# A change to a kernel

A Trainium2 kernel in raw Bass for eight cores. Each change is traced through the code before it is run; then its result is given, and at the end why.

## The inputs

From the reference program:

~~~python
kernel_name = 'mk_sandwich_d1_jaxref_1024_4a10fc'
def setup_inputs(seed: int = 0):
    np.random.seed(seed)
    _w = jnp.asarray
    def _L0_attn_setup():
        import jax, jax.numpy as jnp
        import numpy as np
        B, S, HID = (4, 1024, 1024)
        H, D = (16, 64)
        NEG_INF = -10000000000.0
        def rope_alternate(inputs, position, min_timescale=1.0, max_timescale=10000.0):
            d = inputs.shape[-1]
            half = d // 2
            fraction = 2.0 * jnp.arange(half, dtype=jnp.float32) / d
            timescale = min_timescale * (max_timescale / min_timescale) ** fraction
            sinusoid = position[:, :, None, None] / timescale
            sin, cos = (jnp.sin(sinusoid), jnp.cos(sinusoid))
            first, second = jnp.split(inputs, 2, axis=-1)
            return jnp.concatenate([(first * cos - second * sin).astype(inputs.dtype), (second * cos + first * sin).astype(inputs.dtype)], axis=-1)
        key = jax.random.key(seed)
        k1, k2, k3 = jax.random.split(key, 3)
        x = jax.random.normal(k1, (B, S, HID), dtype=jnp.float32)
        wqkv = jax.random.normal(k2, (HID, 3 * H * D), dtype=jnp.float32) * (1.0 / np.sqrt(HID))
        wo = jax.random.normal(k3, (H * D, HID), dtype=jnp.float32) * (1.0 / np.sqrt(H * D))
        return {'x': x, 'wqkv': wqkv, 'wo': wo}
    _L0_attn_in = _L0_attn_setup()
    def _L0_ffn_setup():
        import jax, jax.numpy as jnp
        import numpy as np
        HIDDEN = 1024
        INNER = 4096
        def _weight_quant(w):
            scale = 1.0 / jnp.clip(jnp.mean(jnp.abs(w)), 1e-05)
            wq = jnp.clip(jnp.round(w * scale), -1.0, 1.0) / scale
            return w + jax.lax.stop_gradient(wq - w)
        def _act_quant(x):
            scale = 127.0 / jnp.clip(jnp.max(jnp.abs(x), axis=-1, keepdims=True), 1e-05)
            xq = jnp.clip(jnp.round(x * scale), -128.0, 127.0) / scale
            return x + jax.lax.stop_gradient(xq - x)
        def _bitlinear(x, w):
            return jnp.einsum('bsi,oi->bso', _act_quant(x), _weight_quant(w))
        key = jax.random.key(seed)
        k0, k1, k2, k3 = jax.random.split(key, 4)
        x = jax.random.normal(k0, (4, 2048, HIDDEN), dtype=jnp.float32)
        w_gate = jax.random.normal(k1, (INNER, HIDDEN), dtype=jnp.float32) / np.sqrt(HIDDEN)
        w_up = jax.random.normal(k2, (INNER, HIDDEN), dtype=jnp.float32) / np.sqrt(HIDDEN)
        w_down = jax.random.normal(k3, (HIDDEN, INNER), dtype=jnp.float32) / np.sqrt(INNER)
        return {'x': x, 'w_gate': w_gate, 'w_up': w_up, 'w_down': w_down}
    _L0_ffn_in = _L0_ffn_setup()
    _d = {
        "L0_attn_x": _L0_attn_in["x"],
        "L0_attn_wqkv": _L0_attn_in["wqkv"],
        "L0_attn_wo": _L0_attn_in["wo"],
        "L0_ffn_w_gate": _L0_ffn_in["w_gate"],
        "L0_ffn_w_up": _L0_ffn_in["w_up"],
        "L0_ffn_w_down": _L0_ffn_in["w_down"],
    }
    _x0 = _d["L0_attn_x"]
    _d["L0_attn_x"] = jax.random.normal(jax.random.fold_in(jax.random.key(seed), 1), (4, 4096, 1024), dtype=_x0.dtype)
    del _x0
    return _d
~~~

## The kernel

This version passes the check below. Parts that the changes do not touch are left out, as marked.

~~~python
import numpy as np
import ml_dtypes
from contextlib import ExitStack
import concourse.bass as bass
import concourse.mybir as mybir
from concourse.bass_utils import run_bass_kernel_spmd
F32 = mybir.dt.float32
BF16 = mybir.dt.bfloat16
FP8 = mybir.dt.float8e4
AF = mybir.ActivationFunctionType
ALU = mybir.AluOpType
AX = mybir.AxisListType.X
B, S, DM, H, DH, INNER = 4, 4096, 1024, 16, 64, 4096
NT = 2048
NKB = S // 128
EPS = 1e-5
MAGIC = 12582912.0
PI = 3.14159274
C1 = 6.28125
C2 = 0.0019353071795864769
# ... lines 21 to 26 stand in the diff
    M_ORDER += chunks[:3] + ([(s_ - 1, None)] if s_ else []) + chunks[3:]
M_ORDER += [(3, None)]
NM = len(M_ORDER)
NG = 40
def rows_at(h, s_):
    return NM * h + M_ORDER.index((s_, None)) + 1
def group(n):
# ... lines 34 to 49 stand in the diff
    x_h = nc.dram_tensor("xp", [S, DM], F32, kind="ExternalInput")
    wk_h = nc.dram_tensor("wk", [DM, DM], F32, kind="ExternalInput")
    wq_h = nc.dram_tensor("wq", [DM, DM], F32, kind="ExternalInput")
    wv_h = nc.dram_tensor("wv", [DM, DM], F32, kind="ExternalInput")
    wo_h = nc.dram_tensor("wo", [DM, DM], F32, kind="ExternalInput")
    wg_h = nc.dram_tensor("wgt", [DM, INNER], F32, kind="ExternalInput")
    wu_h = nc.dram_tensor("wut", [DM, INNER], F32, kind="ExternalInput")
    wd_h = nc.dram_tensor("wdt", [INNER, DM], F32, kind="ExternalInput")
    mask_h = nc.dram_tensor("masks", [128, 512], BF16, kind="ExternalInput")
    pos_h = nc.dram_tensor("pos", [128, 1024], F32, kind="ExternalInput")
    frac_h = nc.dram_tensor("frac", [128, 1], F32, kind="ExternalInput")
    idn_h = nc.dram_tensor("ident", [128, 128], BF16, kind="ExternalInput")
    zero_h = nc.dram_tensor("zeros", [2, NT], BF16, kind="ExternalInput")
    out_h = nc.dram_tensor("out", [NT, DM], F32, kind="ExternalOutput")
# ... lines 64 to 74 stand in the diff
    acc = esP.enter_context(nc.psum_tensor("acc", [128, 512], F32))
    mp = [esP.enter_context(nc.psum_tensor("mp%d" % i, [128, 512], F32))
          for i in range(3)]
    esP.close()
    esP = ExitStack()
    esP.enter_context(nc.psum_tensor("sp_acc", [128, 2560], F32))
    mt = [esP.enter_context(nc.psum_tensor("mt%d" % i, [128, 1024], BF16))
          for i in range(3)]
    esP.close()
    lp = es.enter_context(nc.psum_tensor("lp", [128, 2048], F32))
    cp = es.enter_context(nc.psum_tensor("cp", [128, 1024], F32))
    dp = es.enter_context(nc.psum_tensor("dp", [128, 1024], F32))
    def sbuf(stack, name, shape, dt):
# ... lines 88 to 96 stand in the diff
    cc = sbuf(es, "cc", [128, 2], F32)
    esW = ExitStack()
    wt = sbuf(esW, "wt", [128, 2 * 2048], F32)
    esW.close()
    woS = sbuf(es, "woS", [128, 8 * 1024], BF16)
    esA = ExitStack()
    wkS = sbuf(esA, "wkS", [128, 8 * 1024], BF16)
    wqS = sbuf(esA, "wqS", [128, 8 * 1024], BF16)
    wvS = sbuf(esA, "wvS", [128, 8 * 1024], BF16)
    xin = sbuf(esA, "xin", [128, 4 * 1024], F32)
    xn = sbuf(esA, "xn", [128, 4 * 1024], BF16)
    xnT = sbuf(esA, "xnT", [128, 2 * 4096], BF16)
# ... lines 109 to 126 left out
    wgS = sbuf(es, "wgS", [128, 8 * 4096], FP8)
    wuS = sbuf(es, "wuS", [128, 8 * 4096], FP8)
    wdS = sbuf(es, "wdS", [128, 32 * 1024], FP8)
    w8S = [wgS, wuS, wdS]
# ... lines 131 to 141 stand in the diff
    nm = sbuf(esB, "nm", [128, 4], F32)
    tri = sbuf(esB, "tri", [128, 4 * 66], BF16)
    esB.close()
# ... lines 145 to 169 left out
    esC.close()
    def sem(name):
# ... lines 172 to 183 stand in the diff
    d_wt = [sem("d_wt0"), sem("d_wt1")]
    d_wu = [sem("d_wu0"), sem("d_wu1")]
# ... lines 186 to 191 stand in the diff
    d_wo = sem("d_wo")
    d_ct = [sem("d_ct0"), sem("d_ct1")]
# ... lines 194 to 197 left out
    g_cst = sem("g_cst")
# ... lines 199 to 202 left out
    g_kb = sem("g_kb")
    g_w8 = sem("g_w8")
    g_cn = sem("g_cn")
    g_r1 = sem("g_r1")
    g_r2 = sem("g_r2")
    g_r3 = sem("g_r3")
# ... lines 209 to 214 stand in the diff
    s_silu = sem("s_silu")
    s_qt = sem("s_qt")
    v_mv = sem("v_mv")
    v_xn = sem("v_xn")
    v_kr = sem("v_kr")
    v_qr = sem("v_qr")
    v_rot = sem("v_rot")
    v_wsum = sem("v_wsum")
    v_wsc = sem("v_wsc")
    v_m = sem("v_m")
    v_hl = sem("v_hl")
    v_rl = sem("v_rl")
# ... lines 227 to 236 left out
    v_dr = sem("v_dr")
    v_out = sem("v_out")
# ... lines 239 to 245 stand in the diff
    t_o = sem("t_o")
    t_g = sem("t_g")
    t_u = sem("t_u")
    t_dn = sem("t_dn")
    def weight_src(n):
        wi, r = divmod(n, 16)
        if wi < 2:
            src = w_in[wi].ap()[(r // 2) * 128:(r // 2 + 1) * 128,
                                (r % 2) * 2048:(r % 2 + 1) * 2048]
        else:
            src = w_in[2].ap()[r * 256:(r + 1) * 256, :].rearrange(
                "(a p) f -> p a f", p=128)
        return src, wi, r * 2048
    def wt_half(n):
        if n < 32:
            return wt[:, (n % 2) * 2048:(n % 2 + 1) * 2048]
# ... lines 262 to 282 stand in the diff
            e.wait_ge(v_rot, n + 1)
            if r < 4:
                dst = bass.AP(kt_h, g * 256 * S + c * 512,
                              [[S, 128], [128 * S, 2], [1, 512]])
                src = bass.AP(kst, p * 1024, [[4096, 128], [512, 2], [1, 512]])
            else:
                dst = bass.AP(qt_h, g * 256 * NT + c * 256,
                              [[NT, 128], [128 * NT, 2], [1, 256]])
                src = bass.AP(kst, p * 1024, [[4096, 128], [512, 2], [1, 256]])
            e.dma_start(dst, src).then_inc(d_ks[p], 16)
        for t in range(4):
# ... lines 294 to 309 stand in the diff
            e.wait_ge(d_ks[p], 16 * 2 * NCH)
# ... lines 311 to 317 stand in the diff
            if h >= 3:
                e.wait_ge(t_pv, NG * (h - 2))
            for half in range(2):
                r0 = (2 * g + half) * 128 + j * 32
                e.dma_start(kT[b][half * 32:half * 32 + 32, :],
                            kt_h.ap()[r0:r0 + 32, :]).then_inc(d_k[b], 16)
                e.dma_start(qT[b][half * 32:half * 32 + 32, :],
                            qt_h.ap()[r0:r0 + 32, :]).then_inc(d_k[b], 16)
            e.dma_start(qT[b][64:66, :], zero_h.ap()).then_inc(d_k[b], 16)
        def load_v(p):
# ... lines 328 to 346 stand in the diff
            e.dma_start(rb[:], bass.AP(rl_h, h * NT, [[0, 64], [1, NT]])
                        ).then_inc(d_rb, 16)
        def store_ctx(h):
            e.wait_ge(g_cn, h + 1)
# ... lines 351 to 362 stand in the diff
            sums(h, 1)
            if h > 0:
# ... lines 365 to 370 stand in the diff
                load_v(h // 2 + 2)
        spread(H - 1)
        store_ctx(H - 1)
        e.wait_ge(d_ctx, 16 * H)
# ... lines 375 to 385 left out
        for i in range(-1, 18):
# ... lines 387 to 404 left out
            if 0 <= i < 16:
                if i >= 2:
                    e.wait_ge(t_dn, i - 1)
                for qh in range(4):
                    e.wait_ge(v_hq, 4 * i + qh + 1)
                    e.dma_start_transpose(
                        bass.AP(hqT, (i % 2) * 4096 + qh * 1024,
                                [[8192, 128], [128, 8], [1, 128]]),
                        hq[:, qh * 1024:(qh + 1) * 1024]).then_inc(d_hqT, 16)
        e.wait_ge(d_out[0], 16 * 8)
        e.wait_ge(d_out[1], 16 * 8)
# ... lines 416 to 422 stand in the diff
            e.dma_start(bass.AP(w_s, 0, [[8192, 128], [1024, 8], [1, 1024]]),
                        w.ap().rearrange("(a p) f -> p a f", p=128)
                        ).then_inc(done, 16)
        load_wx(wk_h, wkS, d_wk)
        def rstd(n, mv, o, rs, done):
            e.tensor_scalar(rs[:, o + 1:o + 2], mv[:, o + 1:o + 2], EPS, None,
                            ALU.add).then_inc(g_ve, 1)
            e.wait_ge(g_ve, n + 1)
            e.tensor_tensor(rs[:, o:o + 1], rs[:, o + 1:o + 2], cc[:, 0:1],
                            ALU.pow).then_inc(done, 1)
# ... lines 433 to 439 left out
        for i in range(2):
            a = ang[:, i * 1024:(i + 1) * 1024]
            e.tensor_scalar(a, pos[:], inv[:, 0:1], i * PI / 2, ALU.mult,
                            ALU.add).then_inc(g_an, 1)
            e.wait_ge(g_an, 6 * i + 1)
            e.tensor_scalar(trn[:], a, 0.15915494309189535, MAGIC, ALU.mult,
                            ALU.add).then_inc(g_an, 1)
            e.wait_ge(g_an, 6 * i + 2)
            e.tensor_scalar(tq[:], trn[:], -MAGIC, -C1, ALU.add,
                            ALU.mult).then_inc(g_an, 1)
            e.wait_ge(g_an, 6 * i + 3)
            e.tensor_tensor(a, a, tq[:], ALU.add).then_inc(g_an, 1)
            e.wait_ge(g_an, 6 * i + 4)
            e.tensor_scalar(tq[:], trn[:], -MAGIC, -C2, ALU.add,
                            ALU.mult).then_inc(g_an, 1)
            e.wait_ge(g_an, 6 * i + 5)
            e.tensor_tensor(a, a, tq[:], ALU.add).then_inc(g_an, 1)
# ... lines 457 to 462 left out
        e.wait_ge(t_v, NKB)
        e.wait_ge(s_ve, NKB)
        e.wait_ge(v_rot, 8 * NCH)
        for p in range(4):
# ... lines 467 to 475 stand in the diff
        def load_w(n):
            src = weight_src(n)[0]
# ... lines 478 to 493 stand in the diff
        def divide(h):
# ... lines 495 to 506 stand in the diff
            ternary(3 * h + 1)
            ternary(3 * h + 2)
        e.dma_start(bass.AP(woS, 0, [[8192, 128], [1024, 8], [1, 1024]]),
                    wo_h.ap().rearrange("(p r) f -> r p f", r=128)
                    ).then_inc(d_wo, 16)
        divide(H - 1)
        e.wait_ge(d_ctx, 16 * H)
        for i in range(-1, 18):
# ... lines 515 to 521 left out
            if 0 <= k < 16:
# ... lines 523 to 526 left out
                e.drain()
                e.tensor_tensor(rs3[:, 2:3], rs3[:, 1:2], cc[:, 0:1],
                                ALU.pow)
                e.drain()
                e.tensor_tensor(rs3[:, 0:1], rs3[:, 2:3], sdv[:, o:o + 1],
                                ALU.mult).then_inc(g_r3, 1)
    def program_scalar(e):
        def load_w(n):
            if n >= 2:
                e.wait_ge(s_ws, n - 1)
            e.dma_start(wt_half(n), weight_src(n)[0]).then_inc(d_wt[n % 2], 16)
        def weight_sum(n):
            e.wait_ge(d_wt[n % 2], 16 * (n // 2 + 1))
# ... lines 540 to 547 stand in the diff
            e.dma_start(val_h.ap()[:, t * 1040:(t + 1) * 1040],
                        vst[:, p * 1040:(p + 1) * 1040]).then_inc(d_vs[p], 16)
        def values(t):
            p, j = t % 2, t % 4
            e.wait_ge(t_v, t + 1)
            if t >= 2:
# ... lines 554 to 564 stand in the diff
                         ang[:, i * 1024:(i + 1) * 1024],
# ... lines 566 to 575 left out
        e.wait_ge(g_cst, 1)
# ... lines 577 to 588 stand in the diff
            if h >= 2:
                e.wait_ge(g_cn, h - 1)
            e.activation(st[h % 2][0:65, s_ * 512:(s_ + 1) * 512],
# ... lines 592 to 597 stand in the diff
            e.wait_ge(t_qk, n + 1)
            if n >= 3:
                e.wait_ge(t_pv, n - 2)
            e.activation(
                bass.AP(pt, (n % 3) * 1024 + o,
                        [[3072, 128], [512, 2], [1, 512 - o]]),
                bass.AP(sp, (n % 2) * 1024 + o,
                        [[2048, 128], [512, 2], [1, 512 - o]]),
# ... lines 606 to 611 stand in the diff
            for c in range(8):
# ... lines 613 to 625 left out
    def program_vector(e):
        def stats(t):
# ... lines 628 to 635 left out
            e.drain()
# ... lines 637 to 661 stand in the diff
                e.wait_ge(t_q, 4 * c + j + 1)
# ... lines 663 to 672 stand in the diff
            e.tensor_tensor(a, fs, cs, ALU.mult)
            e.tensor_tensor(b, sf, sn, ALU.mult).then_inc(read, 1)
            if n >= 4:
                e.wait_ge(d_ks[p], 16 * (n // 4))
            e.drain()
# ... lines 678 to 682 left out
            e.drain().then_inc(v_rot, 1)
# ... lines 684 to 686 left out
        for c in range(NCH):
            for r in range(8):
                if c + 1 < NCH and r % 2 == 0:
                    stats(4 * (c + 1) + r // 2)
                if c == 0 and r == 0:
                    e.wait_ge(d_tab, 16 * 32)
# ... lines 693 to 717 stand in the diff
            e.wait_ge(t_m, n + 1)
            if c is None:
                e.tensor_copy(qT[h % 3][64:66, i * 512:(i + 1) * 512],
                              mt[n % 3][64:66, 0:512]).then_inc(v_m, 1)
            else:
                j, s_ = i % 4, i // 4
                w = 512 if i % 2 or c < i // 2 else 256
                if i % 4 == 0 and c == 0:
                    e.drain()
                e.reduce_max(mc[:, j * 8 + c:j * 8 + c + 1],
                             mp[n % 3][:, 0:w], axis=AX).then_inc(v_m, 1)
                if j == 3 and c == i // 2:
                    e.drain()
                    for a in range(2):
                        e.reduce_max(
# ... lines 733 to 735 left out
                            axis=AX, negate=True)
                    e.drain()
                    e.tensor_copy(bass.AP(tri, 64, [[264, 128], [66, 4]]),
                                  nm[:])
                    e.drain()
                    e.tensor_tensor(bass.AP(tri, 65, [[264, 128], [66, 4]]),
# ... lines 742 to 748 stand in the diff
        e.wait_ge(d_ctx, 16 * H)
        def stats_of(src, o, bs, mv, done):
            e.bn_stats(bs[:, 0:6], src[:, o:o + 512])
            e.bn_stats(bs[:, 6:12], src[:, o + 512:o + 1024])
            e.drain()
            e.bn_aggr(mv[:], bs[:]).then_inc(done, 1)
# ... lines 755 to 757 left out
        def front2(j):
# ... lines 759 to 761 left out
            e.tensor_scalar(x1, cp[:], mv1[:, 0:1], rs1[:, 0:1],
                            ALU.subtract, ALU.mult).then_inc(v_or, 1)
            e.wait_ge(d_xr[j % 2], 16 * (j // 2 + 1))
            e.drain()
            e.tensor_add(x1, x1, xr[:, (j % 2) * 1024:(j % 2 + 1) * 1024]
                         ).then_inc(v_x1, 1)
            e.drain()
            stats_of(x1b, o, bs2, mv2, v_mv2)
        def front3(j):
# ... lines 771 to 775 left out
            e.drain()
            e.reduce_max(qs[:, 0:1], zb[:], axis=AX,
                         apply_absolute_value=True)
            e.drain()
            e.tensor_scalar(qs[:, 1:2], qs[:, 0:1], 1e-5, None, ALU.max)
            e.drain()
# ... lines 782 to 784 left out
            e.drain().then_inc(v_sgu, 1)
            e.tensor_scalar(qs[:, 3:4], qs[:, 2:3], 127.0, None, ALU.mult)
            e.drain()
# ... lines 788 to 791 left out
            e.drain()
# ... lines 793 to 797 left out
        def last2(k):
# ... lines 799 to 803 left out
            e.tensor_scalar(ob, dp[:], mv3[:, 0:1], rs3[:, 0:1],
                            ALU.subtract, ALU.mult).then_inc(v_dr, 1)
            e.drain()
            e.tensor_add(ob, ob, x1b[:, (k % 4) * 1024:(k % 4 + 1) * 1024]
                         ).then_inc(v_out, 1)
        def h_chunk(i, c):
# ... lines 810 to 813 left out
            e.scalar_tensor_tensor(
# ... lines 815 to 817 left out
                ALU.mult, ALU.mult).then_inc(v_h, 1)
        def h_max(half):
            e.drain()
# ... lines 821 to 823 left out
        def h_quant(i):
            o = (i % 4) * 2
            e.drain()
            e.tensor_max(hs[:, 2:3], hs[:, 0:1], hs[:, 1:2])
            e.drain()
            e.tensor_scalar(hs[:, 3:4], hs[:, 2:3], 1e-5, None, ALU.max)
            e.drain()
# ... lines 831 to 833 left out
            e.drain()
            e.tensor_scalar(hs[:, 5:6], hs[:, 4:5], 127.0, None,
                            ALU.mult).then_inc(v_hsc, 1)
# ... lines 837 to 840 left out
            for qh in range(4):
                e.wait_ge(s_qt, 4 * i + qh + 1)
                e.tensor_scalar(hq[:, qh * 1024:(qh + 1) * 1024],
                                hbuf[:, qh * 1024:(qh + 1) * 1024],
                                MAGIC, None, ALU.subtract).then_inc(v_hq, 1)
            e.drain()
# ... lines 847 to 871 left out
        for k in (14, 15):
            last1(k)
# ... lines 874 to 930 stand in the diff
            i, c = M_ORDER[r]
            k, q = kT[h % 3], qT[h % 3]
            if n >= 3:
                e.wait_ge(v_m, n - 2)
            if c is None:
                e.wait_ge(v_hl, 4 * h + i + 1)
                for j in range(4):
                    x = e.transpose(mt[n % 3][0:66, j * 128:(j + 1) * 128],
                                    tri[:, j * 66:(j + 1) * 66], idn[:])
                x.then_inc(t_m, 1)
                return
            if r == 0:
# ... lines 943 to 950 stand in the diff
                             start=False, stop=True)
            x.then_inc(t_m, 1)
        def scores(n):
            h, s_, m = group(n)
            k, q = kT[h % 3], qT[h % 3]
            j = max(0, m - 4 * s_)
            if m == 0:
                e.wait_ge(v_m, rows_at(h, s_))
            if n >= 2:
                e.wait_ge(s_exp, n - 1)
            for a in range(2):
# ... lines 962 to 969 stand in the diff
                                 msk[:, a * 128:(a + 1) * 128], start=False,
                                 stop=True)
            x.then_inc(t_qk, 1)
        def context(n):
            h, s_, m = group(n)
            o = max(0, m - 4 * s_) * 128
            if m == 0 and h % 2 == 0 and s_ == 0:
                e.wait_ge(d_v[h // 2 % 2], 16 * (h // 4 + 1))
            if m == 0 and n > 0:
                e.wait_ge(s_ev, 4 * h + s_)
            e.wait_ge(s_exp, n + 1)
            for a in range(2):
# ... lines 982 to 988 stand in the diff
            x.then_inc(t_pv, 1)
# ... lines 990 to 992 left out
        for n in range(NG * H):
            if n + 1 < NG * H:
# ... lines 995 to 1004 left out
        e.wait_ge(s_ev, 4 * H)
# ... lines 1006 to 1017 left out
        def gate_up(ti):
            e.wait_ge(d_xqT, 16 * (ti + 1))
            for c in range(8):
# ... lines 1021 to 1023 left out
                for w, o, done in ((wgS, 0, t_g), (wuS, 1024, t_u)):
# ... lines 1025 to 1031 left out
                    i.then_inc(done, 1)
# ... lines 1033 to 1046 left out
        e.wait_ge(g_w8, NWT)
# ... lines 1048 to 1120 left out
~~~

## The check

Each version is built for the chip and then run in the instruction-level simulator with its race detector on. The run must end, and the outputs must be finite and agree with the reference within bounds. A version can fail by a data race, a semaphore race, a deadlock, NaN or inf, wrong values, a read of memory that it has not written, or a refusal by the build. The simulator fills memory that was never written with NaN and refuses most reads of bytes that still belong to an earlier tile.

## Change 1, to the kernel above

~~~diff
--- before.py
+++ after.py
@@ -21,6 +21,8 @@
 MASKED = -8e10
 NCH = 8
 NWT = 48
+NWA = 24
+NWB = 4 * (NWT - NWA)
 M_ORDER = []
 for s_ in range(4):
     chunks = [(4 * s_ + j, c) for j in range(4) for c in range((4 * s_ + j) // 2 + 1)]
@@ -34,16 +36,21 @@
     h, r = divmod(n, NG)
     s_ = 0 if r < 4 else 1 if r < 12 else 2 if r < 24 else 3
     return h, s_, r - 2 * s_ * (s_ + 1)
+COST = [0.0]
+for r_ in range(NG):
+    s_, m_ = group(r_)[1:]
+    COST.append(COST[-1] + (4.0 if m_ < 4 * s_ else 4.5 - (m_ - 4 * s_)))
 def maxima_at(n):
     h, r = divmod(n, NG)
     if h == 0 and r < 24:
         s_ = group(n)[1]
         a, b, r0, k = rows_at(0, s_), rows_at(0, s_ + 1), 2 * s_ * (s_ + 1), 4 * s_ + 4
-        return a + (b - a) * (r - r0) // k
-    if h == 0:
-        a = rows_at(0, 3)
-        return a + (2 * NM - a) * (r - 24) // 16
-    return min(NM * (h + 1) + NM * r // NG, NM * H)
+    elif h == 0:
+        a, b, r0, k = rows_at(0, 3), 2 * NM, 24, 16
+    else:
+        a, b, r0, k = NM * (h + 1), NM * (h + 2), 0, NG
+    done = (COST[r] - COST[r0]) / (COST[r0 + k] - COST[r0])
+    return min(a + int((b - a) * done), NM * H)
 def build_nc():
     nc = bass.Bass("TRN2", target_bir_lowering=False)
     es = ExitStack()
@@ -64,11 +71,15 @@
     kt_h = nc.dram_tensor("kt", [8 * 128, S], BF16, kind="Internal")
     qt_h = nc.dram_tensor("qt", [8 * 128, NT], BF16, kind="Internal")
     val_h = nc.dram_tensor("v", [128, NKB * 1040], BF16, kind="Internal")
+    ls_h = nc.dram_tensor("ls", [H, NT], F32, kind="Internal")
     rl_h = nc.dram_tensor("rl", [H, NT], F32, kind="Internal")
+    ws_h = nc.dram_tensor("ws", [128, 3], F32, kind="Internal")
     ctx_h = nc.dram_tensor("ctx", [128, 8 * NT], BF16, kind="Internal")
     w_in = [wg_h, wu_h, wd_h]
     esP = ExitStack()
-    pj = esP.enter_context(nc.psum_tensor("pj", [128, 4096], F32))
+    pj = esP.enter_context(nc.psum_tensor("pj", [128, 3072], F32))
+    tp = [esP.enter_context(nc.psum_tensor("tp%d" % i, [128, 1024], BF16))
+          for i in range(2)]
     esP.close()
     esP = ExitStack()
     sp = esP.enter_context(nc.psum_tensor("sp", [128, 2048], F32))
@@ -88,9 +99,10 @@
         return stack.enter_context(nc.sbuf_tensor(name, shape, dt))
     idn = sbuf(es, "idn", [128, 128], BF16)
     msk = sbuf(es, "msk", [128, 512], BF16)
-    onesf = sbuf(es, "onesf", [128, 128], F32)
-    wsum = sbuf(es, "wsum", [128, NWT], F32)
-    wst3 = sbuf(es, "wst3", [128, 4], F32)
+    wsum = sbuf(es, "wsum", [128, NWA + NWB], F32)
+    wpt = sbuf(es, "wpt", [128, 4], F32)
+    wal = sbuf(es, "wal", [128, 3 * 128], F32)
+    wtot = sbuf(es, "wtot", [128, 4], F32)
     wsc = sbuf(es, "wsc", [128, 4], F32)
     wm = sbuf(es, "wm", [128, 4], F32)
     wm127 = sbuf(es, "wm127", [128, 4], F32)
@@ -131,11 +143,12 @@
     esB = ExitStack()
     kT = [sbuf(esB, "kT%d" % i, [128, S], BF16) for i in range(3)]
     qT = [sbuf(esB, "qT%d" % i, [128, NT], BF16) for i in range(3)]
-    vP = [sbuf(esB, "vP%d" % i, [128, NKB * 130], BF16) for i in range(2)]
+    vP = [sbuf(esB, "vP%d" % i, [128, NKB * 130 + 64], BF16) for i in range(2)]
     pt = sbuf(esB, "pt", [128, 3 * 1024], BF16)
     st = [sbuf(esB, "st%d" % i, [128, NT], F32) for i in range(2)]
-    lg = sbuf(esB, "lg", [128, 512], F32)
-    rg = sbuf(esB, "rg", [128, 512], F32)
+    lg = sbuf(esB, "lg", [128, 2 * 16], F32)
+    rg = sbuf(esB, "rg", [128, 2 * 16], F32)
+    wb = sbuf(esB, "wb", [128, 2 * 512], F32)
     rb = sbuf(esB, "rb", [64, NT], F32)
     cn = sbuf(esB, "cn", [64, NT], BF16)
     mc = sbuf(esB, "mc", [128, 32], F32)
@@ -172,12 +185,12 @@
         return es.enter_context(nc.semaphore(name))
     d_frac = sem("d_frac")
     d_pos = sem("d_pos")
-    d_cst = sem("d_cst")
+    d_idn = sem("d_idn")
+    d_msk = sem("d_msk")
     d_wk = sem("d_wk")
     d_wq = sem("d_wq")
     d_wv = sem("d_wv")
     d_x = [sem("d_x%d" % i) for i in range(4)]
-    d_xt = [sem("d_xt0"), sem("d_xt1")]
     d_tab = sem("d_tab")
     d_ks = [sem("d_ks%d" % i) for i in range(4)]
     d_vs = [sem("d_vs0"), sem("d_vs1")]
@@ -186,6 +199,10 @@
     d_k = [sem("d_k%d" % i) for i in range(3)]
     d_v = [sem("d_v0"), sem("d_v1")]
     d_l = [sem("d_l0"), sem("d_l1")]
+    d_lg = [sem("d_lg0"), sem("d_lg1")]
+    d_wb = [sem("d_wb0"), sem("d_wb1")]
+    d_wp = sem("d_wp")
+    d_wa = sem("d_wa")
     d_rl = sem("d_rl")
     d_rb = sem("d_rb")
     d_ctx = sem("d_ctx")
@@ -209,6 +226,8 @@
     s_inv = sem("s_inv")
     s_tab = sem("s_tab")
     s_ws = sem("s_ws")
+    s_wb = sem("s_wb")
+    s_xt = sem("s_xt")
     s_ve = sem("s_ve")
     s_exp = sem("s_exp")
     s_ev = sem("s_ev")
@@ -239,7 +258,7 @@
     t_k = sem("t_k")
     t_q = sem("t_q")
     t_v = sem("t_v")
-    t_ws = sem("t_ws")
+    t_tp = sem("t_tp")
     t_m = sem("t_m")
     t_qk = sem("t_qk")
     t_pv = sem("t_pv")
@@ -262,21 +281,13 @@
         return bass.AP(wt, (n % 2) * 2048, [[4096, 128], [1024, 2], [1, 1024]])
     def program_sync(e):
         e.dma_start(frac[:], frac_h.ap()).then_inc(d_frac, 16)
+        e.dma_start(idn[:], idn_h.ap()).then_inc(d_idn, 16)
         def load_x(t):
             if t >= 4:
                 e.wait_ge(v_xn, t - 3)
             e.dma_start(xin[:, (t % 4) * 1024:(t % 4 + 1) * 1024],
                         x_h.ap()[t * 128:(t + 1) * 128, :]
                         ).then_inc(d_x[t % 4], 16)
-        def turn(t):
-            c, j = divmod(t, 4)
-            e.wait_ge(v_xn, t + 1)
-            if c >= 2:
-                e.wait_ge(t_v, 4 * (c - 1))
-            e.dma_start_transpose(
-                bass.AP(xnT, (c % 2) * 4096 + j * 128,
-                        [[8192, 128], [512, 8], [1, 128]]),
-                xn[:, j * 1024:(j + 1) * 1024]).then_inc(d_xt[c % 2], 16)
         def store_rot(n):
             c, r = divmod(n, 8)
             g, p = r % 4, n % 4
@@ -294,16 +305,13 @@
             load_x(t)
         e.dma_start(pos[:], pos_h.ap()).then_inc(d_pos, 16)
         for t in range(4):
-            turn(t)
             load_x(t + 4)
-        e.dma_start(idn[:], idn_h.ap()).then_inc(d_cst, 16)
-        e.dma_start(msk[:], mask_h.ap()).then_inc(d_cst, 16)
+        e.dma_start(msk[:], mask_h.ap()).then_inc(d_msk, 16)
         for c in range(NCH):
             for r in range(8):
                 store_rot(8 * c + r)
                 if r % 2 == 0 and c + 1 < NCH:
                     t = 4 * (c + 1) + r // 2
-                    turn(t)
                     if t + 4 < NKB:
                         load_x(t + 4)
         for p in range(4):
@@ -311,7 +319,7 @@
         e.wait_ge(d_vs[0], 16 * 2 * NCH)
         e.wait_ge(d_vs[1], 16 * 2 * NCH)
         e.wait_ge(t_v, NKB)
-        e.wait_ge(s_ws, NWT)
+        e.wait_ge(s_ws, NWA)
         def load_kq(h):
             g, j = divmod(h, 4)
             b = h % 3
@@ -328,19 +336,34 @@
             if p >= 2:
                 e.wait_ge(t_pv, 2 * NG * (p - 1))
             e.dma_start(
-                bass.AP(vP[p % 2], 0, [[NKB * 130, 128], [130, NKB], [1, 130]]),
+                bass.AP(vP[p % 2], 0, [[NKB * 130 + 64, 128], [130, NKB], [1, 130]]),
                 bass.AP(val_h, p * 130, [[NKB * 1040, 128], [1040, NKB], [1, 130]])
             ).then_inc(d_v[p % 2], 16)
         def sums(h, s_):
             e.wait_ge(s_ev, 4 * h + s_ + 1)
-            e.dma_start(lg[32 * (h % 2) + s_:32 * (h % 2) + s_ + 1, :],
+            e.dma_start(ls_h.ap()[h:h + 1, s_ * 512:(s_ + 1) * 512],
                         st[h % 2][64:65, s_ * 512:(s_ + 1) * 512]
                         ).then_inc(d_l[h % 2], 16)
+        def load_sums(h):
+            p = h % 2
+            e.wait_ge(d_l[p], 64 * (h // 2 + 1))
+            if h >= 2:
+                e.wait_ge(v_rl, h - 1)
+            e.dma_start(lg[:, p * 16:(p + 1) * 16],
+                        bass.AP(ls_h, h * NT, [[16, 128], [1, 16]])
+                        ).then_inc(d_lg[p], 16)
+        def scale_sums(n):
+            e.wait_ge(v_wsum, n + 1)
+            e.dma_start(ws_h.ap(), wpt[:, 0:3]
+                        ).then_inc(d_wp, 16)
+            e.wait_ge(d_wp, 16 * (n + 1))
+            e.dma_start(wal[:], bass.AP(ws_h, 0, [[0, 128], [1, 384]])
+                        ).then_inc(d_wa, 16)
         def spread(h):
             e.wait_ge(v_rl, h + 1)
-            r0 = 32 * (h % 2)
-            e.dma_start(bass.AP(rl_h, h * NT, [[512, 4], [1, 512]]),
-                        rg[r0:r0 + 4, :]).then_inc(d_rl, 16)
+            e.dma_start(bass.AP(rl_h, h * NT, [[16, 128], [1, 16]]),
+                        rg[:, (h % 2) * 16:(h % 2) * 16 + 16]
+                        ).then_inc(d_rl, 16)
             e.wait_ge(d_rl, 16 * (h + 1))
             if h > 0:
                 e.wait_ge(g_cn, h)
@@ -351,12 +374,16 @@
             e.dma_start(ctx_h.ap()[(h % 2) * 64:(h % 2) * 64 + 64,
                                    (h // 2) * NT:(h // 2 + 1) * NT],
                         cn[:]).then_inc(d_ctx, 16)
+        e.wait_ge(g_kb, 1)
         load_kq(0)
         load_kq(1)
         load_v(0)
+        scale_sums(0)
         load_kq(2)
         load_v(1)
         for h in range(H):
+            if h == 4:
+                scale_sums(1)
             sums(h, 0)
             if h > 0:
                 spread(h - 1)
@@ -365,6 +392,7 @@
                 store_ctx(h - 1)
             sums(h, 2)
             sums(h, 3)
+            load_sums(h)
             if h + 3 < H:
                 load_kq(h + 3)
             if h % 2 == 1 and h // 2 + 2 < 8:
@@ -416,7 +444,6 @@
     def program_gpsimd(e):
         e.memset(cc[:, 0:1], -0.5)
         e.memset(cc[:, 1:2], MAGIC)
-        e.memset(onesf[:], 1.0)
         e.memset(bass.AP(vst, 64, [[2080, 128], [65, 32], [1, 1]]), 1.0)
         e.drain().then_inc(g_cst, 1)
         def load_wx(w, w_s, done):
@@ -467,9 +494,14 @@
             e.wait_ge(d_ks[p], 16 * 2 * NCH)
         e.wait_ge(d_vs[0], 16 * 2 * NCH)
         e.wait_ge(d_vs[1], 16 * 2 * NCH)
-        e.wait_ge(s_ws, NWT)
+        e.wait_ge(s_ws, NWA)
         for b in range(3):
-            e.memset(kT[b][64:66, :], 1.0)
+            e.memset(kT[b][64:128, :], 1.0)
+            e.drain()
+            e.memset(qT[b][64:128, :], 0.0)
+            e.drain()
+        for b in range(2):
+            e.memset(vP[b][:, NKB * 130:NKB * 130 + 64], 0.0)
             e.drain()
         e.memset(tri[:], 0.0)
         e.drain().then_inc(g_kb, 1)
@@ -478,16 +510,24 @@
             e.dma_start(wt_half(n), src).then_inc(d_wu[n % 2], 16)
         def ternary(n):
             src, wi, o = weight_src(n)
-            w = wt[:, (n % 2) * 2048:(n % 2 + 1) * 2048]
             e.wait_ge(d_wu[n % 2], 16 * (n // 2 + 1))
-            e.tensor_scalar(w, w, wsc[:, wi:wi + 1], MAGIC, ALU.mult, ALU.add)
-            e.drain()
-            e.tensor_scalar(w, w, MAGIC + 1.0, MAGIC - 1.0, ALU.min, ALU.max)
-            e.drain()
-            e.tensor_scalar(w, w, -MAGIC, 1.0, ALU.add, ALU.mult)
-            e.drain()
-            e.tensor_copy(w8S[wi][:, o:o + 2048], w,
-                          saturate=False).then_inc(g_w8, 1)
+            w = [wt[:, i:i + 512] for i in range((n % 2) * 2048,
+                                                 (n % 2) * 2048 + 2048, 512)]
+            for i in range(4):
+                e.tensor_scalar(w[i], w[i], wsc[:, wi:wi + 1], MAGIC,
+                                ALU.mult, ALU.add)
+            e.drain()
+            for i in range(4):
+                e.tensor_scalar(w[i], w[i], MAGIC + 1.0, MAGIC - 1.0, ALU.min,
+                                ALU.max)
+            e.drain()
+            for i in range(4):
+                e.tensor_scalar(w[i], w[i], -MAGIC, 1.0, ALU.add, ALU.mult)
+            e.drain()
+            for i in range(4):
+                x = e.tensor_copy(w8S[wi][:, o + i * 512:o + (i + 1) * 512],
+                                  w[i], saturate=False)
+            x.then_inc(g_w8, 1)
             e.drain()
             if n + 2 < NWT:
                 load_w(n + 2)
@@ -495,12 +535,17 @@
             e.wait_ge(d_rb, 16 * (h + 1))
             if h > 0:
                 e.wait_ge(d_ctx, 16 * h)
-            e.tensor_tensor(cn[:], st[h % 2][0:64, :], rb[:],
-                            ALU.mult).then_inc(g_cn, 1)
+            for i in range(0, NT, 512):
+                x = e.tensor_tensor(cn[:, i:i + 512], st[h % 2][0:64, i:i + 512],
+                                    rb[:, i:i + 512], ALU.mult)
+            x.then_inc(g_cn, 1)
+            e.drain()
         e.wait_ge(v_wsc, 1)
         load_w(0)
         load_w(1)
         for h in range(H):
+            if h == 5:
+                e.wait_ge(v_wsc, 2)
             ternary(3 * h)
             if h > 0:
                 divide(h - 1)
@@ -540,8 +585,18 @@
             e.drain()
             e.activation(wab[:], wt[:, (n % 2) * 2048:(n % 2 + 1) * 2048],
                          AF.Abs, accum_out=wsum[:, n:n + 1]).then_inc(s_ws, 1)
-            if n + 2 < NWT:
+            if n + 2 < NWA:
                 load_w(n + 2)
+        def turned(t):
+            c, j = divmod(t, 4)
+            e.wait_ge(t_tp, t + 1)
+            if c >= 2:
+                e.wait_ge(t_v, 4 * (c - 1))
+            e.activation(
+                bass.AP(xnT, (c % 2) * 4096 + j * 128,
+                        [[8192, 128], [512, 8], [1, 128]]),
+                bass.AP(tp[t % 2], 0, [[1024, 128], [128, 8], [1, 128]]),
+                AF.Copy).then_inc(s_xt, 1)
         def store_v(t):
             p = t % 2
             e.wait_ge(s_ve, t + 1)
@@ -554,11 +609,14 @@
                 e.wait_ge(d_vs[p], 16 * (t // 2))
             e.activation(
                 bass.AP(vst, p * 1040, [[2080, 128], [65, 16], [1, 64]]),
-                bass.AP(pj, j * 1024, [[4096, 128], [64, 16], [1, 64]]),
+                bass.AP(pj, (2 + j) % 3 * 1024,
+                        [[3072, 128], [64, 16], [1, 64]]),
                 AF.Copy).then_inc(s_ve, 1)
         e.wait_ge(d_frac, 16)
         e.activation(inv[:], frac[:], AF.Exp,
                      scale=-9.210340371976184).then_inc(s_inv, 1)
+        for t in range(4):
+            turned(t)
         for i in range(2):
             e.wait_ge(g_red, i + 1)
             e.activation(tab[:, i * 1024:(i + 1) * 1024],
@@ -577,12 +635,16 @@
         load_w(0)
         load_w(1)
         for c in range(NCH):
-            for n in range(6 * c, 6 * c + 6):
-                weight_sum(n)
+            for j in range(3):
+                weight_sum(3 * c + j)
+                if c + 1 < NCH:
+                    turned(4 * c + 4 + j)
             for t in range(4 * c, 4 * c + 4):
                 values(t)
                 if t > 0:
                     store_v(t - 1)
+                if t == 4 * c and c + 1 < NCH:
+                    turned(4 * c + 7)
         store_v(NKB - 1)
         def evacuate(h, s_):
             e.wait_ge(t_pv, NG * h + 2 * (s_ + 1) * (s_ + 2))
@@ -592,6 +654,24 @@
                          acc[0:65, :], AF.Copy).then_inc(s_ev, 1)
         e.wait_ge(d_vs[0], 16 * 2 * NCH)
         e.wait_ge(d_vs[1], 16 * 2 * NCH)
+        def load_wb(x):
+            n, q = NWA + x // 4, x % 4
+            src = weight_src(n)[0]
+            src = src[:, q * 512:(q + 1) * 512] if n < 32 else \
+                src[:, q // 2, q % 2 * 512:q % 2 * 512 + 512]
+            e.dma_start(wb[:, x % 2 * 512:x % 2 * 512 + 512], src
+                        ).then_inc(d_wb[x % 2], 16)
+        def piece_sum(x):
+            if x > 0:
+                e.wait_ge(s_wb, x)
+            if x + 1 < NWB:
+                load_wb(x + 1)
+            e.wait_ge(d_wb[x % 2], 16 * (x // 2 + 1))
+            w = wb[:, x % 2 * 512:x % 2 * 512 + 512]
+            e.activation(w, w, AF.Abs, accum_out=wsum[:, NWA + x:NWA + x + 1]
+                         ).then_inc(s_wb, 1)
+        e.wait_ge(g_kb, 1)
+        load_wb(0)
         for n in range(NG * H):
             h, s_, m = group(n)
             o = max(0, m - 4 * s_) * 128
@@ -606,6 +686,8 @@
                 AF.Exp, scale=0.125).then_inc(s_exp, 1)
             if m == 0 and n > 0:
                 evacuate(h if s_ else h - 1, (s_ - 1) % 4)
+            if n % 2 == 1 and n // 2 < NWB:
+                piece_sum(n // 2)
         evacuate(H - 1, 3)
         for i in range(16):
             e.wait_ge(v_sgu, i + 1)
@@ -637,25 +719,25 @@
             e.bn_aggr(mva[:, p * 2:p * 2 + 2],
                       bsa[:, p * 12:p * 12 + 12]).then_inc(v_mv, 1)
         def normalise(t):
-            p, c = t % 2, t // 4
+            p = t % 2
             x = (t % 4) * 1024
             e.wait_ge(g_rs, t + 1)
-            if c >= 1:
-                e.wait_ge(d_xt[(c - 1) % 2], 64 * ((c - 1) // 2 + 1))
+            if t >= 4:
+                e.wait_ge(t_tp, t - 3)
             e.tensor_scalar(xn[:, x:x + 1024], xin[:, x:x + 1024],
                             mva[:, p * 2:p * 2 + 1], rsa[:, p * 2:p * 2 + 1],
                             ALU.subtract, ALU.mult).then_inc(v_xn, 1)
         def rotate(c, r):
             n, p = 8 * c + r, r % 4
             j = r % 4
+            b = r % 3 * 1024
             if r < 4:
                 e.wait_ge(t_k, 4 * c + j + 1)
                 w, read = 512, v_kr
                 cs = bass.AP(cosT, c * 512, [[S, 128], [0, 2], [1, 512]])
                 sn = bass.AP(sinT, c * 512, [[S, 128], [0, 2], [1, 512]])
-                fs = bass.AP(pj, j * 1024, [[4096, 128], [512, 2], [1, 512]])
-                sf = bass.AP(pj, j * 1024 + 512,
-                             [[4096, 128], [-512, 2], [1, 512]])
+                fs = bass.AP(pj, b, [[3072, 128], [512, 2], [1, 512]])
+                sf = bass.AP(pj, b + 512, [[3072, 128], [-512, 2], [1, 512]])
                 a = bass.AP(t1, 0, [[1024, 128], [512, 2], [1, 512]])
                 b = bass.AP(t2, 0, [[1024, 128], [512, 2], [1, 512]])
             else:
@@ -663,10 +745,10 @@
                 w, read = 256, v_qr
                 cs = bass.AP(cosT, c * 512, [[S, 128], [0, 2], [256, 2], [1, 128]])
                 sn = bass.AP(sinT, c * 512, [[S, 128], [0, 2], [256, 2], [1, 128]])
-                fs = bass.AP(pj, j * 1024,
-                             [[4096, 128], [512, 2], [128, 2], [1, 128]])
-                sf = bass.AP(pj, j * 1024 + 512,
-                             [[4096, 128], [-512, 2], [128, 2], [1, 128]])
+                fs = bass.AP(pj, b,
+                             [[3072, 128], [512, 2], [128, 2], [1, 128]])
+                sf = bass.AP(pj, b + 512,
+                             [[3072, 128], [-512, 2], [128, 2], [1, 128]])
                 a = bass.AP(t1, 0, [[1024, 128], [512, 2], [128, 2], [1, 128]])
                 b = bass.AP(t2, 0, [[1024, 128], [512, 2], [128, 2], [1, 128]])
             e.drain()
@@ -693,25 +775,33 @@
                 rotate(c, r)
                 if c + 1 < NCH and r % 2 == 0:
                     normalise(4 * (c + 1) + r // 2)
-        e.wait_ge(s_ws, NWT)
-        e.reduce_sum(wst3[:, 0:3],
-                     bass.AP(wsum, 0, [[NWT, 128], [16, 3], [1, 16]]),
-                     axis=AX)
-        e.memset(wst3[:, 3:4], 0.0)
-        e.drain().then_inc(v_wsum, 1)
-        e.wait_ge(t_ws, 1)
-        e.tensor_scalar(wm[:], pj[:, 0:4], 1.0 / (INNER * DM), 1e-5, ALU.mult,
-                        ALU.max)
-        e.drain()
-        e.reciprocal(wsc[:], wm[:]).then_inc(v_wsc, 1)
-        e.tensor_scalar(wm127[:], wm[:], 1.0 / 127.0, None, ALU.mult)
+        def weight_scales(n):
+            e.wait_ge(d_wa, 16 * (n + 1))
+            e.reduce_sum(wtot[:, 0:3],
+                         bass.AP(wal, 0, [[384, 128], [1, 3], [3, 128]]),
+                         axis=AX)
+            e.drain()
+            e.tensor_scalar(wm[:, 0:3], wtot[:, 0:3], 1.0 / (INNER * DM),
+                            1e-5, ALU.mult, ALU.max)
+            e.drain()
+            e.reciprocal(wsc[:, 0:3], wm[:, 0:3])
+            e.tensor_scalar(wm127[:, 0:3], wm[:, 0:3], 1.0 / 127.0, None,
+                            ALU.mult)
+            e.drain().then_inc(v_wsc, 1)
+        def partition_sums(cols):
+            for i, (a, b) in enumerate(cols):
+                e.reduce_sum(wpt[:, i:i + 1], wsum[:, a:b], axis=AX)
+            e.drain().then_inc(v_wsum, 1)
+        e.wait_ge(s_ws, NWA)
+        partition_sums(((0, 16), (16, 24), (16, 24)))
         e.wait_ge(g_kb, 1)
         def reciprocals(h):
-            r0 = 32 * (h % 2)
-            e.wait_ge(d_l[h % 2], 64 * (h // 2 + 1))
+            p = h % 2
+            e.wait_ge(d_lg[p], 16 * (h // 2 + 1))
             if h >= 2:
                 e.wait_ge(d_rl, 16 * (h - 1))
-            e.reciprocal(rg[r0:r0 + 4, :], lg[r0:r0 + 4, :]).then_inc(v_rl, 1)
+            e.reciprocal(rg[:, p * 16:(p + 1) * 16],
+                         lg[:, p * 16:(p + 1) * 16]).then_inc(v_rl, 1)
         for n in range(NM * H):
             h, r = divmod(n, NM)
             i, c = M_ORDER[r]
@@ -742,7 +832,14 @@
                                     nm[:],
                                     bass.AP(tri, 64, [[264, 128], [66, 4]]),
                                     ALU.subtract).then_inc(v_hl, 1)
-            if h >= 2 and r == 12:
+            if n == NM:
+                weight_scales(0)
+            if h == 5 and r == 40:
+                e.wait_ge(s_wb, NWB)
+                partition_sums(((0, 16), (16, 56), (56, 120)))
+            if h == 5 and r == 70:
+                weight_scales(1)
+            if h >= 2 and r == 24:
                 reciprocals(h - 2)
         reciprocals(H - 2)
         reciprocals(H - 1)
@@ -874,57 +971,91 @@
             last2(k)
     def program_tensor(e):
         e.wait_ge(d_wk, 16)
+        def turn(t):
+            e.wait_ge(v_xn, t + 1)
+            if t >= 2:
+                e.wait_ge(s_xt, t - 1)
+            for k in range(8):
+                o = (t % 4) * 1024 + k * 128
+                i = e.transpose(tp[t % 2][:, k * 128:(k + 1) * 128],
+                                xn[:, o:o + 128], idn[:])
+            i.then_inc(t_tp, 1)
         def project(w, rhs, o, col, width):
             for k in range(8):
                 i = e.matmul(pj[:, o:o + width],
                              w[:, k * 1024 + col:k * 1024 + col + 128],
                              rhs(k), start=(k == 0), stop=(k == 7))
             return i
+        e.wait_ge(d_idn, 16)
+        for t in range(4):
+            turn(t)
+        e.wait_ge(d_wk, 16)
         for c in range(NCH):
             x0 = (c % 2) * 4096
-            e.wait_ge(d_xt[c % 2], 64 * (c // 2 + 1))
+            e.wait_ge(s_xt, 4 * (c + 1))
             def all_tokens(k):
                 return xnT[:, x0 + k * 512:x0 + (k + 1) * 512]
             def own_tokens(k):
                 return bass.AP(xnT, x0 + k * 512,
                                [[8192, 128], [256, 2], [1, 128]])
-            for g in range(4):
-                if c > 0:
-                    e.wait_ge(s_ve, 4 * (c - 1) + g + 1)
+            def keys(g):
+                if g < 3 and c > 0:
+                    e.wait_ge(s_ve, 4 * (c - 1) + g + 2)
+                elif g == 3:
+                    e.wait_ge(v_kr, 4 * c + 1)
                 for half in range(2):
-                    i = project(wkS, all_tokens, g * 1024 + half * 512,
+                    i = project(wkS, all_tokens, g % 3 * 1024 + half * 512,
                                 g * 256 + half * 128, 512)
                 i.then_inc(t_k, 1)
-            if c == 0:
-                e.wait_ge(d_wq, 16)
-            for g in range(4):
-                e.wait_ge(v_kr, 4 * c + g + 1)
+            def queries(g):
+                if g < 3:
+                    e.wait_ge(v_kr, 4 * c + g + 2)
+                else:
+                    e.wait_ge(v_qr, 4 * c + 1)
                 for half in range(2):
-                    i = project(wqS, own_tokens, g * 1024 + half * 512,
+                    i = project(wqS, own_tokens,
+                                (4 + g) % 3 * 1024 + half * 512,
                                 g * 256 + half * 128, 256)
                 i.then_inc(t_q, 1)
-            if c == 0:
-                e.wait_ge(d_wv, 16)
-            for j in range(4):
-                e.wait_ge(v_qr, 4 * c + j + 1)
+            def values(j):
+                if j < 3:
+                    e.wait_ge(v_qr, 4 * c + j + 2)
+                else:
+                    e.wait_ge(s_ve, 4 * c + 1)
                 for half in range(2):
+                    o = (8 + j) % 3 * 1024 + half * 512
                     for k in range(8):
                         i = e.matmul(
-                            pj[:, j * 1024 + half * 512:
-                               j * 1024 + (half + 1) * 512],
+                            pj[:, o:o + 512],
                             xnT[:, x0 + k * 512 + j * 128:
                                 x0 + k * 512 + (j + 1) * 128],
                             wvS[:, k * 1024 + half * 512:
                                 k * 1024 + (half + 1) * 512],
                             start=(k == 0), stop=(k == 7))
                 i.then_inc(t_v, 1)
-        e.wait_ge(v_wsum, 1)
-        e.wait_ge(g_cst, 1)
+            def turn_next(j):
+                if c + 1 < NCH:
+                    turn(4 * (c + 1) + j)
+            for g in range(3):
+                keys(g)
+            turn_next(0)
+            keys(3)
+            if c == 0:
+                e.wait_ge(d_wq, 16)
+            queries(0)
+            turn_next(1)
+            queries(1)
+            queries(2)
+            turn_next(2)
+            queries(3)
+            if c == 0:
+                e.wait_ge(d_wv, 16)
+            values(0)
+            turn_next(3)
+            for j in range(1, 4):
+                values(j)
         e.wait_ge(s_ve, NKB)
-        e.matmul(pj[:, 0:4], onesf[:], wst3[:], start=True,
-                 stop=True).then_inc(t_ws, 1)
-        e.wait_ge(v_wsc, 1)
-        e.wait_ge(d_cst, 32)
+        e.wait_ge(d_msk, 16)
         e.wait_ge(g_kb, 1)
         def maxima(n):
             h, r = divmod(n, NM)
@@ -943,8 +1074,8 @@
                 e.wait_ge(d_k[h % 3], 80 * (h // 3 + 1))
             last = c == i // 2
             w = 512 if i % 2 or not last else 256
-            x = e.matmul(mp[n % 3][:, 0:w], q[0:66, i * 128:(i + 1) * 128],
-                         k[0:66, c * 512:c * 512 + w], start=True,
+            x = e.matmul(mp[n % 3][:, 0:w], q[:, i * 128:(i + 1) * 128],
+                         k[:, c * 512:c * 512 + w], start=True,
                          stop=not last)
             if last:
                 x = e.matmul(mp[n % 3][:, w - 256:w], idn[:], msk[:, 256:512],
@@ -962,8 +1093,8 @@
                 kb = 2 * m + a
                 o = (n % 2) * 1024 + a * 512
                 x = e.matmul(sp[:, o + j * 128:o + 512],
-                             k[0:66, kb * 128:(kb + 1) * 128],
-                             q[0:66, s_ * 512 + j * 128:(s_ + 1) * 512],
+                             k[:, kb * 128:(kb + 1) * 128],
+                             q[:, s_ * 512 + j * 128:(s_ + 1) * 512],
                              start=True, stop=m < 4 * s_)
                 if m >= 4 * s_:
                     x = e.matmul(sp[:, o + j * 128:o + (j + 1) * 128], idn[:],
@@ -982,7 +1113,7 @@
                 kb = 2 * m + a
                 po = (n % 3) * 1024 + a * 512
                 vo = kb * 130 + (h % 2) * 65
-                x = e.matmul(acc[0:65, o:512], vP[h // 2 % 2][:, vo:vo + 65],
+                x = e.matmul(acc[:, o:512], vP[h // 2 % 2][:, vo:vo + 128],
                              pt[:, po + o:po + 512],
                              start=(m == 0 and a == 0),
                              stop=(m == 4 * s_ + 3 and a == 1))
~~~

### Trace

1. Hunks in order:
- NWA=24, NWB=96: the weight sums split into two phases.
- COST and `maxima_at`: new pacing of the maxima rows.
- DRAM `ls`, `ws`; `pj` cut to 3072 F32 plus two bf16 `tp`.
- `wsum` 120 columns; `wpt`, `wal`, `wtot` new; `onesf`, `wst3` gone; `vP` gains 64 columns; `lg`, `rg` 32 columns; `wb` new.
- Semaphores `d_idn`, `d_msk`, `d_lg`, `d_wb`, `d_wp`, `d_wa`, `s_wb`, `s_xt`, `t_tp`; `d_cst`, `d_xt`, `t_ws` gone.
- Sync: no DMA transposes of `xn` (`turn` gone); `load_sums`, `scale_sums`, a new `spread`.
- GpSimd: wider memsets, `ternary` and `divide` in pieces, `v_wsc` 2 at h == 5.
- Scalar: `turned`, three sums per chunk, `piece_sum` inside attention.
- Vector: slot `r % 3`, `weight_scales`, `partition_sums`, later `reciprocals`.
- Tensor: `turn`, three-slot projections, full 128-row operands.

2. PSUM. `pj` takes 12288 B, which is 6 banks, and `tp` takes 2 more: 8 in all. Slots over one chunk are keys 0,1,2,0, queries 1,2,0,1, values 2,0,1,2. Vector's `r % 3` gives 0,1,2,0,1,2,0,1, and Scalar's `(2 + j) % 3` gives 2,0,1,2. All agree, and 12 uses per chunk bring the order back to slot 0.

3. Is a slot overwritten early? For c=1, keys(0) in slot 0 follows value j=1 of chunk 0, and its wait is `s_ve` 2. keys(3) follows key 0, with `v_kr` 4c+1. queries(3) follows query 0, with `v_qr` 4c+1. values(0) in slot 2 follows query 1, with `v_qr` 4c+2. values(3) follows value 0, with `s_ve` 4c+1. Each is the exact count. In `rotate`, integer `b` is used in `fs` and `sf` before it is rebound.

4. Transposes. `turn(t)` waits `s_xt` t-1, which is the read of tile t-2 from the same `tp`. `normalise(t)` waits `t_tp` t-3, which frees `xn` slot t%4. `turned` for chunk c waits `t_v` 4(c-1), the last use of that half of `xnT`. A bf16 transpose into PSUM and a bf16 read by ScalarE are legal by the Trainium skill on PSUM. The interleaving advances: turn_next(2) needs rotate(c,4), which needs queries(0), issued earlier. Before `sp` reuses the banks, `s_ve` NKB, the last `v_qr` wait and `s_xt` 32 have been passed.

5. Padding. kT[64:128] is 1.0 and qT[64:128] is 0.0 before `g_kb`, and Sync waits `g_kb` before its loads. The last vP column read is 31*130+65+128 = 4223 of 4224. Every byte there has a writer.

6. Weight columns. Chunks 0–23 fill columns 0–23; chunks 24–47 fill 24–119 in pieces of 512. `partition_sums(((0, 16), (16, 56), (56, 120)))` covers 16, 8+32 and 64 columns correctly. The first call gives placeholders for weights 1 and 2, but ternary(0..14) uses only weight 0, and ternary(15) comes after `v_wsc` 2.

7. When does the second phase become ready? Scalar runs `if n % 2 == 1 and n // 2 < NWB: piece_sum(n // 2)`. The last piece, 95, runs at n = 191, which is head 4, r = 31. So `s_wb` reaches 96 only after exp 191, which waits `t_qk` 192, that is scores(191).

8. Who waits for it? Vector, after processing a row: `if h == 5 and r == 40: e.wait_ge(s_wb, NWB)`. NM is 6+14+22+30+4 = 76, so that row has index 420, and `v_m` stands at 421 while Vector waits. Does Tensor need more of `v_m` before scores(191)?

9. `maxima` has `if n >= 3: e.wait_ge(v_m, n - 2)`. Row 423 needs 421 and passes. Row 424 (head 5, r=44) needs 422 and cannot pass until Vector moves.

10. Where does row 424 fall in Tensor's queue? For h=4, `maxima_at` is 380 + int(76 * done). The costs of the four blocks are 12, 28, 44 and 60, total 144. COST[24] = 84 gives int(44.33) = 44, rows through 423. COST[25] = 88 gives int(46.44) = 46, which includes rows 424 and 425. So they belong to position n = 185.

11. The call of `maxima_at` is in the left-out lines 995 to 1004. Could it lag enough for scores(191) to be issued first? In head 0, `maxima_at` at the first group of block s_ equals exactly `rows_at(0, s_)`, and `scores` waits `v_m` for that same number on the same queue. A target applied several groups late would leave head 0 stuck, in the older version too. So the printed lines place the rows for position 185 near scores(185), six groups before scores(191).

12. Following it: Tensor stops at row 424 waiting `v_m` 422. Vector is stopped after row 420 waiting `s_wb` 96. Scalar has at most exps up to about 186, so `s_wb` is about 93, and it waits `t_qk`. No other increment of `v_m` or `s_wb` exists in the printed lines. The three engines form a cycle. Sync also sits in `scale_sums(1)` waiting `v_wsum` 2, which comes from the same Vector point.

13. Remaining places, briefly. `scale_sums(0)` needs only `v_wsum` 1, signalled before Vector's loop, so `weight_scales(0)` at n == 76 closes. `load_wb(x + 1)` waits `s_wb` x, which frees its half. `lg` reuse waits `v_rl` h-1. `weight_scales(1)` rewrites `wsc[:, 0:3]`, while ternary(13) and (14), which follow divide(3) and so a `spread(3)` issued after `scale_sums(1)`, read column 0 with no order against it. That is a possible race, but it lies behind the wait in step 8.

14. Weighing: the unordered `wsc` write comes after row 450 of the maxima, which the cycle keeps from being reached. The cycle follows from counts alone, on every schedule: 96 pieces end at group 191, while row 44 of head 5 stands near group 185. The forecast is a hang in head 4 of attention, with slight doubt for the unprinted call site.

Verdict before the run: it deadlocks (chance of passing: 5 in 100).

### Result

The version deadlocked.

~~~text
DeadlockException: Deadlock detected!
simulate(): machine quiescent with 5 timeline(s) still parked — deadlock:
  Core 0: DVE waits for ACT, ACT waits for PE, PE waits for DVE.
  Core 0: DVE is stuck at I-4418 (EventSemaphore, just before kernel.py:793): s_wb (Sem161) is 93 and must be >= 96. ACT I-9208 (Activation, kernel.py:671) would add 1, but comes 9 instructions after I-9199, where ACT is stuck; 2 more instructions would add to it.
  Core 0: ACT is stuck at I-9199 (EventSemaphore, just before kernel.py:681): t_qk (Sem195) is 186 and must be >= 187. PE I-15492 (Matmult, kernel.py:1095) would add 1, but comes 10 instructions after I-15482, where PE is stuck; 453 more instructions would add to it.
  Core 0: PE is stuck at I-15482 (EventSemaphore, just before kernel.py:1077): v_m (Sem175) is 421 and must be >= 422. DVE I-4424 (TensorReduce, kernel.py:817) would add 1, but comes 6 instructions after I-4418, where DVE is stuck; 794 more instructions would add to it.
  Core 0: PL is stuck at I-1432 (EventSemaphore, just before kernel.py:539): d_rb (Sem136) is 48 and must be >= 64. SP I-368 (DMACopy, kernel.py:370) would add 16, but comes 10 instructions after I-358, where SP is stuck; 12 more instructions would add to it.
  Core 0: SP is stuck at I-358 (EventSemaphore, just before kernel.py:357): v_wsum (Sem173) is 1 and must be >= 2. DVE I-4422 (Drain, just before kernel.py:817) would add 1, but comes 4 instructions after I-4418, where DVE is stuck.
~~~

## Trying a fix

Steps 7 to 12 found it: DVE holds at s_wb 93 of 96, ACT at t_qk 186 of 187, PE at v_m 421 of 422. The wait must follow row 40 by enough rows for scores(191). Step 13's column 0 rewrite also needs mending.

~~~diff
--- before.py
+++ after.py
@@ -782,9 +782,9 @@
                          axis=AX)
             e.drain()
-            e.tensor_scalar(wm[:, 0:3], wtot[:, 0:3], 1.0 / (INNER * DM),
+            e.tensor_scalar(wm[:, n:3], wtot[:, n:3], 1.0 / (INNER * DM),
                             1e-5, ALU.mult, ALU.max)
             e.drain()
-            e.reciprocal(wsc[:, 0:3], wm[:, 0:3])
-            e.tensor_scalar(wm127[:, 0:3], wm[:, 0:3], 1.0 / 127.0, None,
+            e.reciprocal(wsc[:, n:3], wm[:, n:3])
+            e.tensor_scalar(wm127[:, n:3], wm[:, n:3], 1.0 / 127.0, None,
                             ALU.mult)
             e.drain().then_inc(v_wsc, 1)
@@ -835,5 +835,5 @@
             if n == NM:
                 weight_scales(0)
-            if h == 5 and r == 40:
+            if h == 5 and r == 62:
                 e.wait_ge(s_wb, NWB)
                 partition_sums(((0, 16), (16, 56), (56, 120)))
~~~

After row 442 v_m is 443, so Tensor stops only at row 446, near group 195, past scores(191). weight_scales(1) at row 450 still has its DMA, and divide(3) can precede evacuate(5, 0) at group 204. Column 0 is no longer rewritten while ternary reads it. The unprinted call site and the feed-forward part, which this version has not yet reached, leave some risk. Chance of passing: 85 in 100.

The patched version passed the check.

The pass bears out the later wait: the cycle is gone, with all 96 pieces kept in attention. That Tensor stops "near group 195" rests on the left-out call site. No run tested the `n:3` slices alone, nor was the patched version run on a chip. The patch gives up part of the gap before `weight_scales(1)`, now 8 rows instead of 30. `scale_sums(1)` still holds Sync before `sums(4, 0)` and `spread(3)`, and could be placed later.

## Why change 1 failed

The rule comes from the code: each engine runs its stream in order, so a wait may not stand before work that its own count needs through the other engines. Before the change, Vector's `e.wait_ge(s_ws, NWT)` stood ahead of the maxima loop, and the sums needed no maxima. A chip would hang too, since the semaphore counts are the same there (not run).

The trace in hindsight. The forecast of a deadlock was right. Steps 7 to 10 decided it. Step 11 reasoned about a call site in left-out lines; the result settles that row 424 stands after scores(185) and before scores(186). The possible race of step 13 on `wsc` column 0 was not reached in the first run. The patched version no longer rewrites that column, since `weight_scales(1)` writes `wsc[:, n:3]`, so its pass does not show whether the race would have been reported.

To carry over. When work is moved into another engine's paced loop, compute the group at which its last count is signalled, and compare it with the point at which the waiting engine's stall stops the engine that feeds that loop.
